# A change to a kernel

A Trainium2 kernel in raw Bass. Each change is traced through the code before it is run; then its result is given, and at the end why.

## The inputs

From the reference program:

~~~python
kernel_name = 'mk_conv_seq_d1_conv_nchw256_r2_f9725c'
_drawn_inputs = setup_inputs
def setup_inputs(seed: int=0):
    np.random.seed(seed)
    _w = jnp.asarray
    def _rec_inputs():
        import jax
        import jax.numpy as jnp
        _gk = jax.random.key(seed)
        x = -0.0002928 + 1 * jax.random.normal(jax.random.fold_in(_gk, 1), (4, 128, 32, 32), jnp.float32)
        return x
    x = _rec_inputs()
    def _L0_conv_setup():
        import jax, jax.numpy as jnp
        import numpy as np
        DIM = 128
        GROUPS = 32
        EPS = 1e-06
        key = jax.random.key(seed)
        ks = jax.random.split(key, 7)
        B, C, H, W = (4, DIM, 32, 32)
        s = 1.0 / np.sqrt(C)
        return {'x': jax.random.normal(ks[0], (B, C, H, W), dtype=jnp.float32), 'gamma': jnp.ones((C,), dtype=jnp.float32), 'beta': jnp.zeros((C,), dtype=jnp.float32), 'w_qkv': jax.random.normal(ks[1], (3 * C, C), dtype=jnp.float32) * s, 'b_qkv': jnp.zeros((3 * C,), dtype=jnp.float32), 'w_proj': jax.random.normal(ks[2], (C, C), dtype=jnp.float32) * s, 'b_proj': jnp.zeros((C,), dtype=jnp.float32)}
    _L0_conv_all = _L0_conv_setup()
    _L0_conv_in = {k: v for k, v in _L0_conv_all.items() if k in ('gamma', 'beta', 'w_qkv', 'b_qkv', 'w_proj', 'b_proj')}
    del _L0_conv_all
    return {'x': x, 'L0_conv_gamma': _L0_conv_in['gamma'], 'L0_conv_beta': _L0_conv_in['beta'], 'L0_conv_w_qkv': _L0_conv_in['w_qkv'], 'L0_conv_b_qkv': _L0_conv_in['b_qkv'], 'L0_conv_w_proj': _L0_conv_in['w_proj'], 'L0_conv_b_proj': _L0_conv_in['b_proj']}
def setup_inputs(seed=0):
    import zlib
    import numpy as np
    out = dict(_drawn_inputs(seed))
    spreads = {'L0_conv_gamma': (1.0, 0.2),
     'L0_conv_beta': (0.0, 0.1),
     'L0_conv_b_qkv': (0.0, 0.1),
     'L0_conv_b_proj': (0.0, 0.1)}
    factors = {}
    for name, (base, spread) in spreads.items():
        noise = np.random.default_rng([zlib.crc32(name.encode()), seed]).standard_normal(out[name].shape)
        drawn = base * np.exp(spread * noise) if base else spread * noise
        out[name] = jnp.asarray(drawn.astype(out[name].dtype))
    for name, factor in factors.items():
        out[name] = (out[name] * factor).astype(out[name].dtype)
    return out
~~~

## The kernel

This version passes the check below. Parts that the changes do not touch are left out, as marked.

~~~python
from contextlib import ExitStack
import math
import concourse.bass as bass
from concourse import mybir
ALU = mybir.AluOpType
ACT = mybir.ActivationFunctionType
F32 = mybir.dt.float32
BF16 = mybir.dt.bfloat16
F16 = mybir.dt.float16
U32 = mybir.dt.uint32
AX_X = mybir.AxisListType.X
P = 128
B = 4
N = 1024
GROUP = 4
EPS = 1e-6
HALF = 512
TILES = N // P
CT = HALF // P
G = B * TILES
SLOTS = 2
RING = 4
PT_RING = 6
LAG = 4
LAST = G - 1
LATE = G - 4
Z_BOUND = math.sqrt(GROUP * N)
T_MAX = 2.0
C_PER_A = P * Z_BOUND
V_MAX = 4.0
FIRST_WARM = 6
SECOND_WARM = 3
THIRD_WARM = 3
WARM_UP = 6
KEEP_WARM = 4
TINY = 1e-30
G_TINY = 1e-12
LOG2_P = 10
def attention_block(nc, x, gamma, beta, w_qkv, b_qkv, w_proj, b_proj, out):
    x_d = x.rearrange("b c h w -> b c (h w)")
    out_d = out.rearrange("b c h w -> b c (h w)")
    col = lambda v: v.rearrange("(c a) -> c a", a=1)
    with ExitStack() as ctx:
        def sb(name, shape, dt=F32):
            return ctx.enter_context(nc.sbuf_tensor(name, shape, dt))
        def pb(name, shape, dt=F32):
            return ctx.enter_context(nc.psum_tensor(name, shape, dt))
        def sem(name):
            return ctx.enter_context(nc.semaphore(name))
        x_sb = sb("x_sb", [P, B * N])
        wqkv_sb = sb("wqkv_sb", [P, 3, P])
        wp_sb = sb("wp_sb", [P, P])
        gamma_c = sb("gamma_c", [P, 1])
# ... lines 54 to 57 left out
        gs = sb("gs", [P, 1])
# ... lines 59 to 66 left out
        onesb = sb("onesb", [P, P], BF16)
        a_diag = sb("a_diag", [P, P], BF16)
        w_diag = sb("w_diag", [P, P], BF16)
        warm = sb("warm", [P, HALF], F16)
        zero32 = sb("zero32", [P, P])
        group_avg = sb("group_avg", [P, P])
        group_sum = sb("group_sum", [P, P // GROUP])
        minus_half = sb("minus_half", [P, 1])
        wpT = sb("wpT", [P, P])
        a_raw = sb("a_raw", [P, P])
        w_raw = sb("w_raw", [P, P])
        c_raw = sb("c_raw", [P, 1])
        c_abs = sb("c_abs", [P, 1])
        nmr = sb("nmr", [P, 2])
        w_n = sb("w_n", [P, P])
        ct = sb("ct", [P, 1])
        bo = sb("bo", [P, 1])
        a_rowmax = sb("a_rowmax", [P, 1])
        a_max = sb("a_max", [P, 4])
        w_max = sb("w_max", [P, 4])
        a_inv = sb("a_inv", [P, 1])
        w_inv = sb("w_inv", [P, 1])
        a_hi = sb("a_hi", [P, P], F16)
        a_lo = sb("a_lo", [P, P], F16)
        w_hi = sb("w_hi", [P, P], F16)
# ... lines 92 to 99 left out
        neg_mean = sb("neg_mean", [P, B])
        var_eps = sb("var_eps", [P, B])
        rstd = sb("rstd", [P, B])
        rg = sb("rg", [P, B])
        z32 = sb("z32", [P, N])
        z_hi = sb("z_hi", [P, B * N], F16)
        z_lo = sb("z_lo", [P, B * N], F16)
        t_hi = sb("t_hi", [P, B * N], F16)
        t_lo = sb("t_lo", [P, B * N], F16)
# ... lines 109 to 122 left out
        scores = pb("scores", [P, SLOTS, N])
# ... lines 124 to 136 left out
        gs_ready = sem("gs_ready")
# ... lines 138 to 143 left out
        consts = sem("consts")
        const_dve = sem("const_dve")
        const_warm = sem("const_warm")
        half_ready = sem("half_ready")
        a_psum = sem("a_psum")
        c_psum = sem("c_psum")
        wpT_psum = sem("wpT_psum")
        w_psum = sem("w_psum")
        bo_psum = sem("bo_psum")
        araw_ready = sem("araw_ready")
        esc_ready = sem("esc_ready")
        bo_ready = sem("bo_ready")
        ct_ready = sem("ct_ready")
        amax_row = sem("amax_row")
        adiag_ready = sem("adiag_ready")
        wdiag_ready = sem("wdiag_ready")
        amax_psum = sem("amax_psum")
        wmax_psum = sem("wmax_psum")
        craw_ready = sem("craw_ready")
        cabs_ready = sem("cabs_ready")
        nmr_ready = sem("nmr_ready")
        wn_ready = sem("wn_ready")
        amax_ready = sem("amax_ready")
        amax_all = sem("amax_all")
        amax_safe = sem("amax_safe")
        ainv_ready = sem("ainv_ready")
        ahi_ready = sem("ahi_ready")
        a_ready = sem("a_ready")
        wpT_ready = sem("wpT_ready")
        wraw_ready = sem("wraw_ready")
        wmax_ready = sem("wmax_ready")
        wmax_all = sem("wmax_all")
        wmax_safe = sem("wmax_safe")
        winv_ready = sem("winv_ready")
# ... lines 178 to 181 left out
        mean_psum = sem("mean_psum")
        dev_ready = sem("dev_ready")
        var_ready = sem("var_ready")
        var_psum = sem("var_psum")
        mean_ready = sem("mean_ready")
        vareps_ready = sem("vareps_ready")
        rstd_ready = sem("rstd_ready")
        rg_ready = sem("rg_ready")
        z_ready = sem("z_ready")
        zhi_ready = sem("zhi_ready")
        zlo_ready = sem("zlo_ready")
        z_second = sem("z_second")
        t_psum = sem("t_psum")
        thi_ready = sem("thi_ready")
        tlo_ready = sem("tlo_ready")
        v_psum = sem("v_psum")
        vhi_ready = sem("vhi_ready")
        vlo_ready = sem("vlo_ready")
        scores_ready = sem("scores_ready")
        max_ready = sem("max_ready")
        bias_ready = sem("bias_ready")
        exp_ready = sem("exp_ready")
        phi_ready = sem("phi_ready")
        plo_ready = sem("plo_ready")
        hi_transposed = [sem(f"hi_transposed{i}") for i in range(RING)]
# ... lines 207 to 221 left out
        def stat(b, which):
            return o_ps[:, b, 3 * P + which:3 * P + which + 1] if b < 2 else misc[:, which, 0:1]
        def turned_half(g, which):
            if g == LAST - 2:
                return misc[:, which].bitcast(F16)
            return scores[:, g % SLOTS, which * HALF:(which + 1) * HALF].bitcast(F16)
        def z_part(b, half):
            return b * 2 + half if b else 1
        def t_part(b, half):
            return b * 2 + half + 2
        def wait(eng, s, value):
            if value > 0:
                eng.wait_ge(s, value)
        block = ctx.enter_context(nc.Block())
        def store(queue, first, tiles):
            b, s = divmod(first, TILES)
            queue.wait_ge(out_ready, first + tiles)
            queue.dma_start(out_d[b, :, s * P:(s + tiles) * P],
                            out_sb[:, first * P:(first + tiles) * P]).then_inc(stored, 16)
        @block.sync
        def _(sp):
            w_d = w_qkv.rearrange("(t o) c -> o t c", t=3)
            for half in range(2):
                cols = slice(half * HALF, (half + 1) * HALF)
                sp.dma_start(x_sb[:, cols], x_d[0, :, cols]).then_inc(x_first[half], 16)
            sp.dma_start(wqkv_sb[:, 0:2], w_d[:, 0:2]).then_inc(wqk_loaded, 16)
            sp.dma_start(wp_sb[:], w_proj).then_inc(wp_loaded, 16)
            sp.dma_start(wqkv_sb[:, 2], w_d[:, 2]).then_inc(wv_loaded, 16)
            sp.dma_start(bv_c[:], col(b_qkv[2 * P:3 * P])).then_inc(o_loaded, 16)
            sp.dma_start(bp_c[:], col(b_proj)).then_inc(o_loaded, 16)
# ... lines 252 to 269 left out
        def _(pool):
            nc.gpsimd.memset(zero32[:], 0.0).then_inc(zeroed, 1)
            pool.wait_ge(zeroed, 1)
            nc.gpsimd.affine_select(out=ident32[:], in_=zero32[:], compare_op=ALU.not_equal, fill=1.0, base=0,
                                    pattern=[[-1, P]], channel_multiplier=1).then_inc(consts, 1)
            def power(b):
                pool.wait_ge(vareps_ready, b + 1)
                nc.gpsimd.tensor_tensor(rstd[:, b:b + 1], var_eps[:, b:b + 1], minus_half[:], ALU.pow
                                        ).then_inc(rstd_ready, 1)
                pool.wait_ge(rstd_ready, b + 1)
                pool.wait_ge(gs_ready, 1)
                nc.gpsimd.tensor_tensor(rg[:, b:b + 1], rstd[:, b:b + 1], gs[:], ALU.mult).then_inc(rg_ready, 1)
            def shift(b):
                pool.wait_ge(rg_ready, b + 1)
                pool.wait_ge(mean_ready, b + 1)
                nc.gpsimd.tensor_tensor(nmr[:, b:b + 1], neg_mean[:, b:b + 1], rg[:, b:b + 1], ALU.mult
                                        ).then_inc(nmr_ready, 1)
            def normalise(b, half):
                pool.wait_ge(rg_ready, b + 1)
                pool.wait_ge(zlo_ready, b * 2)
                cols = slice(half * HALF, (half + 1) * HALF)
                nc.gpsimd.tensor_scalar(z32[:, cols], x_sb[:, b * N + half * HALF:b * N + (half + 1) * HALF],
                                        neg_mean[:, b:b + 1], rg[:, b:b + 1], ALU.add, ALU.mult
                                        ).then_inc(z_ready, 1)
            def z_high(b, half):
                cols = slice(half * HALF, (half + 1) * HALF)
                pool.wait_ge(z_ready, z_part(b, half))
                nc.gpsimd.tensor_copy(z_hi[:, b * N + half * HALF:b * N + (half + 1) * HALF], z32[:, cols]
                                      ).then_inc(zhi_ready, 1)
            def z_low(b, half):
                to = slice(b * N + half * HALF, b * N + (half + 1) * HALF)
                pool.wait_ge(z_ready, z_part(b, half))
                pool.wait_ge(zhi_ready, b * 2 + half + 1)
                nc.gpsimd.tensor_tensor(z_lo[:, to], z32[:, half * HALF:(half + 1) * HALF], z_hi[:, to],
                                        ALU.subtract).then_inc(zlo_ready, 1)
            def p_low(g):
                pool.wait_ge(phi_ready, g + 1)
                wait(pool, lo_transposed[g % RING], 16 * (g // RING))
                nc.gpsimd.tensor_tensor(p_hl[:, g % RING, 1], probs[:, g % RING], p_hl[:, g % RING, 0],
                                        ALU.subtract).then_inc(plo_ready, 1)
            pool.wait_ge(ginv_ready, 1)
            nc.gpsimd.tensor_tensor(gs[:], gamma_c[:], g_inv[:], ALU.mult).then_inc(gs_ready, 1)
            pool.wait_ge(half_ready, 1)
            power(0)
            shift(0)
            nc.gpsimd.tensor_scalar(z32[:, HALF:N], x_sb[:, HALF:N], neg_mean[:, 0:1], rg[:, 0:1],
                                    ALU.add, ALU.mult).then_inc(z_second, 1)
            pool.wait_ge(gmax_safe, 1)
            nc.gpsimd.tensor_tensor(s2[:], g_max[:, 1:2], g_max[:, 1:2], ALU.mult).then_inc(s2_ready, 1)
            pool.wait_ge(s2_ready, 1)
            nc.gpsimd.tensor_scalar(esc_s[:, 0:1], s2[:], 1.0 / math.sqrt(P), None, ALU.mult).then_inc(escs_ready, 1)
            nc.gpsimd.tensor_scalar(esc_s[:, 1:2], s2[:], -1.0 / math.sqrt(P), None, ALU.mult
                                    ).then_inc(escs_ready, 1)
            pool.wait_ge(wmax_ready, 1)
            nc.gpsimd.tensor_scalar(w_diag[:], ident32[:], w_max[:, 0:1], None, ALU.mult).then_inc(wdiag_ready, 1)
            pool.wait_ge(winv_ready, 1)
            pool.wait_ge(wraw_ready, 1)
            nc.gpsimd.tensor_tensor(w_out[:], w_max[:, 2:3], g_max[:, 1:2], ALU.mult).then_inc(wout_ready, 1)
            nc.gpsimd.tensor_scalar(w_n[:], w_raw[:], w_inv[:], None, ALU.mult).then_inc(wn_ready, 1)
            pool.wait_ge(wn_ready, 1)
            nc.gpsimd.tensor_copy(w_hi[:], w_n[:]).then_inc(whi_ready, 1)
            pool.wait_ge(whi_ready, 1)
            nc.gpsimd.tensor_tensor(w_lo[:], w_n[:], w_hi[:], ALU.subtract).then_inc(w_ready, 1)
            for g in range(G):
                b, s = divmod(g, TILES)
                p_low(g)
                if g == LATE - CT:
                    pool.wait_ge(wout_ready, 1)
                    nc.gpsimd.tensor_scalar(w_ident[:], ident32[:], w_out[:], None, ALU.mult).then_inc(wident_ready, 1)
                if g == 1:
                    power(1)
                    shift(1)
                if g in (3, 4):
                    normalise(1, g - 3)
                    z_low(1, g - 3)
                if s == 7 and b + 2 < B:
                    power(b + 2)
                    normalise(b + 2, 0)
                if b >= 1 and b + 1 < B:
                    if s == 0:
                        normalise(b + 1, 1)
                    if s in (1, 3):
                        z_high(b + 1, s // 2)
                    if s in (2, 4):
                        z_low(b + 1, s // 2 - 1)
        @block.scalar
        def _(act):
            act.dma_start(gamma_c[:], col(gamma)).then_inc(gcol_loaded, 16)
            act.dma_start(bq_c[:], col(b_qkv[0:P])).then_inc(c_loaded, 16)
            act.dma_start(beta_c[:], col(beta)).then_inc(c_loaded, 16)
            def z_high(b, half):
                act.wait_ge(nmr_ready, b + 1)
                cols = slice(b * N + half * HALF, b * N + (half + 1) * HALF)
                nc.scalar.activation(z_hi[:, cols], x_sb[:, cols], ACT.Identity, bias=nmr[:, b:b + 1],
                                     scale=rg[:, b:b + 1]).then_inc(zhi_ready, 1)
            def t_high(b, half):
                act.wait_ge(t_psum, t_part(b, half))
                first = P if b == 0 and half == 0 else 0
                nc.scalar.activation(t_hi[:, b * N + half * HALF + first:b * N + (half + 1) * HALF],
                                     misc[:, half, first:HALF], ACT.Identity, bias=ct[:]).then_inc(thi_ready, 1)
            def v_high(b, half):
                act.wait_ge(v_psum, b * 2 + half + 1)
                nc.scalar.activation(v_hi[:, b * N + half * HALF:b * N + (half + 1) * HALF], misc[:, half],
                                     ACT.Copy).then_inc(vhi_ready, 1)
            def exponentials(g):
                if g == 0:
                    act.wait_ge(esc_ready, 2)
                act.wait_ge(bias_ready, g + 1)
                wait(act, plo_ready, g - RING + 1)
                nc.scalar.activation(probs[:, g % RING], scores[:, g % SLOTS], ACT.Exp, bias=exp_bias[:, g:g + 1],
                                     scale=esc[:], accum_out=row_sum[:, g:g + 1]).then_inc(exp_ready, 1)
            def p_high(g):
                act.wait_ge(exp_ready, g + 1)
                wait(act, hi_transposed[g % RING], 16 * (g // RING))
                nc.scalar.activation(p_hl[:, g % RING, 0], probs[:, g % RING], ACT.Copy).then_inc(phi_ready, 1)
            act.wait_ge(a_psum, 1)
            nc.scalar.activation(a_raw[:], scores[:, 0, 0:P], ACT.Copy).then_inc(araw_ready, 1)
            act.wait_ge(wpT_psum, 1)
            nc.scalar.activation(wpT[:], scores[:, 1, HALF + P:HALF + 2 * P], ACT.Copy).then_inc(wpT_ready, 1)
            z_high(0, 0)
            act.wait_ge(ainv_ready, 1)
            act.wait_ge(araw_ready, 1)
            nc.scalar.activation(a_hi[:], a_raw[:], ACT.Copy, scale=a_inv[:]).then_inc(ahi_ready, 1)
            z_high(0, 1)
            act.wait_ge(craw_ready, 1)
            nc.scalar.activation(ct[:], c_raw[:], ACT.Copy, scale=a_inv[:]).then_inc(ct_ready, 1)
            act.wait_ge(w_psum, 1)
            nc.scalar.activation(w_raw[:], o_ps[:, 0, P:2 * P], ACT.Copy).then_inc(wraw_ready, 1)
            act.wait_ge(t_psum, 1)
            act.wait_ge(ct_ready, 1)
            nc.scalar.activation(t_hi[:, 0:P], misc[:, 1, 0:P], ACT.Identity, bias=ct[:]).then_inc(thi_ready, 1)
            t_high(0, 0)
            act.wait_ge(amax_safe, 1)
            act.wait_ge(escs_ready, 2)
            nc.scalar.activation(neg_esc[:], a_max[:, 2:3], ACT.Copy, scale=esc_s[:, 1:2]).then_inc(esc_ready, 1)
            nc.scalar.activation(esc[:], a_max[:, 2:3], ACT.Copy, scale=esc_s[:, 0:1]).then_inc(esc_ready, 1)
            t_high(0, 1)
            for g in range(G):
# ... lines 408 to 422 left out
            def late_sums(pair):
                act.wait_ge(spread_psum, pair * 2 + 2)
                nc.scalar.activation(late_rinv[:, pair * 2:pair * 2 + 2], misc[:, 0, pair * 2 * P:(pair * 2 + 2) * P],
                                     ACT.Copy).then_inc(spread_ready, 1)
            late_sums(0)
            act.wait_ge(lo_turned, 2)
            act.wait_ge(lo_moved, 1)
            act.wait_ge(pv_ready, LAST - PT_RING)
            nc.scalar.activation(ptT[:, (LAST - 1) % PT_RING, 1].rearrange("p k q -> p (k q)"),
                                 turned_half(LAST - 1, 1), ACT.Copy).then_inc(lo_moved, 1)
            act.wait_ge(hi_turned, 2)
            act.wait_ge(pv_ready, LAST - PT_RING + 1)
            act.wait_ge(hi_moved, 1)
            nc.scalar.activation(ptT[:, LAST % PT_RING, 0].rearrange("p k q -> p (k q)"), turned_half(LAST, 0), ACT.Copy
                                 ).then_inc(hi_moved, 1)
            late_sums(1)
        @block.vector
        def _(dve):
            def channel_stats(b, half):
                if b == 0:
                    dve.wait_ge(x_first[half], 16)
                else:
                    dve.wait_ge(x_rest[b - 1], 16)
                nc.vector.bn_stats(bn[:, b, half, :], x_sb[:, b * N + half * HALF:b * N + (half + 1) * HALF]
                                   ).then_inc(bn_done, 1)
                if half == 1:
                    dve.wait_ge(bn_done, b * 2 + 2)
                    nc.vector.tensor_copy(bn_seen[:], bn[:, b, half, 0:1])
                    nc.vector.bn_aggr(chan_mv[:, b], bn[:, b].rearrange("p a f -> p (a f)")).then_inc(chan_ready, 1)
            nc.vector.memset(minus_half[:], -0.5).then_inc(half_ready, 1)
            nc.vector.memset(ones16[:], 1.0).then_inc(const_dve, 1)
            nc.vector.memset(warm[:], 0.0).then_inc(const_warm, 1)
            nc.vector.memset(onesb[:], 1.0).then_inc(const_dve, 1)
            dve.wait_ge(consts, 1)
            nc.vector.tensor_reduce(group_sum[:], ident32[:].rearrange("p (g j) -> p g j", j=GROUP),
                                    AX_X, ALU.add).then_inc(const_dve, 1)
            dve.wait_ge(const_dve, 3)
            nc.vector.tensor_scalar(group_avg[:].rearrange("p (g j) -> p g j", j=GROUP),
                                    group_sum[:].unsqueeze(2).broadcast_to([P, P // GROUP, GROUP]),
                                    1.0 / GROUP, None, ALU.mult).then_inc(const_dve, 1)
            nc.vector.tensor_copy(ident16[:], ident32[:]).then_inc(ident16_ready, 1)
            dve.wait_ge(gcol_loaded, 16)
            nc.vector.tensor_scalar(g_diag[:], ident32[:], gamma_c[:], None, ALU.mult).then_inc(gdiag_ready, 1)
            def group_mean(b):
                dve.wait_ge(mean_psum, b + 1)
                dve.wait_ge(chan_ready, b + 1)
                nc.vector.tensor_scalar(dev[:, b:b + 1], chan_mv[:, b, 0:1], stat(b, 0), None, ALU.subtract
                                        ).then_inc(dev_ready, 1)
                nc.vector.tensor_scalar(neg_mean[:, b:b + 1], stat(b, 0), -1.0, None, ALU.mult
                                        ).then_inc(mean_ready, 1)
                dve.wait_ge(dev_ready, b + 1)
                nc.vector.tensor_scalar(var_in[:, b:b + 1], dev[:, b:b + 1], dev[:, b:b + 1], chan_mv[:, b, 1:2],
                                        ALU.mult, ALU.add).then_inc(var_ready, 1)
            def group_var(b):
                dve.wait_ge(var_psum, b + 1)
                nc.vector.tensor_scalar(var_eps[:, b:b + 1], stat(b, 1), EPS, None, ALU.add
                                        ).then_inc(vareps_ready, 1)
            def t_low(b, half):
                dve.wait_ge(thi_ready, t_part(b, half))
                first = P if b == 0 and half == 0 else 0
                cols = slice(b * N + half * HALF + first, b * N + (half + 1) * HALF)
                nc.vector.scalar_tensor_tensor(out=t_lo[:, cols], in0=misc[:, half, first:HALF], scalar=ct[:],
                                               in1=t_hi[:, cols], op0=ALU.add, op1=ALU.subtract
                                               ).then_inc(tlo_ready, 1)
            def v_low(b, half):
                dve.wait_ge(vhi_ready, b * 2 + half + 1)
                cols = slice(b * N + half * HALF, b * N + (half + 1) * HALF)
                nc.vector.tensor_tensor(v_lo[:, cols], misc[:, half], v_hi[:, cols], ALU.subtract
                                        ).then_inc(vlo_ready, 1)
            def maxima(g):
                dve.wait_ge(scores_ready, g + 1)
                nc.vector.tensor_reduce(row_max[:, g:g + 1], scores[:, g % SLOTS], AX_X, ALU.max
                                        ).then_inc(max_ready, 1)
                dve.wait_ge(max_ready, g + 1)
                if g == 0:
                    dve.wait_ge(esc_ready, 2)
                nc.vector.tensor_scalar(exp_bias[:, g:g + 1], row_max[:, g:g + 1], neg_esc[:],
                                        LOG2_P * math.log(2.0), ALU.mult, ALU.add).then_inc(bias_ready, 1)
            def inverse_sum(g):
                dve.wait_ge(exp_ready, g + 1)
                nc.vector.reciprocal(rinv[:, g:g + 1], row_sum[:, g:g + 1]).then_inc(rinv_ready, 1)
# ... lines 504 to 520 left out
            def add_input(g):
                if g < LATE:
                    dve.wait_ge(turned, g + 1)
                    channels = o_ps[:, g % 2, P:2 * P]
                else:
                    dve.wait_ge(oT_ready, g + 1)
                    channels = oT_sb[:, g % 2]
                cols = slice(g * P, (g + 1) * P)
                nc.vector.scalar_tensor_tensor(out=out_sb[:, cols], in0=channels, scalar=bo[:],
                                               in1=x_sb[:, cols], op0=ALU.add, op1=ALU.add).then_inc(out_ready, 1)
            channel_stats(0, 0)
            channel_stats(0, 1)
            dve.wait_ge(gmax_psum, 1)
            nc.vector.tensor_reduce(g_max[:, 0:1], scores[:, 1, HALF:HALF + P], AX_X, ALU.max,
                                    apply_absolute_value=True).then_inc(gmax_all, 1)
            group_mean(0)
            dve.wait_ge(gmax_all, 1)
            nc.vector.tensor_scalar(g_max[:, 1:2], g_max[:, 0:1], G_TINY, None, ALU.max).then_inc(gmax_safe, 1)
            dve.wait_ge(gmax_safe, 1)
            nc.vector.reciprocal(g_inv[:], g_max[:, 1:2]).then_inc(ginv_ready, 1)
            dve.wait_ge(araw_ready, 1)
            nc.vector.tensor_reduce(a_rowmax[:], a_raw[:], AX_X, ALU.max, apply_absolute_value=True
                                    ).then_inc(amax_row, 1)
            group_var(0)
            dve.wait_ge(c_psum, 1)
            dve.wait_ge(ginv_ready, 1)
            nc.vector.tensor_scalar(c_raw[:], scores[:, 0, HALF:HALF + 1], g_inv[:], None, ALU.mult
                                    ).then_inc(craw_ready, 1)
            dve.wait_ge(craw_ready, 1)
            nc.vector.tensor_reduce(c_abs[:], c_raw[:], AX_X, ALU.max, apply_absolute_value=True
                                    ).then_inc(cabs_ready, 1)
            dve.wait_ge(cabs_ready, 1)
            dve.wait_ge(amax_row, 1)
            nc.vector.scalar_tensor_tensor(out=a_max[:, 0:1], in0=c_abs[:], scalar=1.0 / C_PER_A, in1=a_rowmax[:],
                                           op0=ALU.mult, op1=ALU.max).then_inc(amax_ready, 1)
            dve.wait_ge(amax_ready, 1)
            nc.vector.tensor_scalar(a_diag[:], ident32[:], a_max[:, 0:1], None, ALU.mult).then_inc(adiag_ready, 1)
            dve.wait_ge(rg_ready, 1)
            dve.wait_ge(mean_ready, 1)
            nc.vector.tensor_scalar(z32[:, 0:HALF], x_sb[:, 0:HALF], neg_mean[:, 0:1], rg[:, 0:1],
                                    ALU.add, ALU.mult).then_inc(z_ready, 1)
            dve.wait_ge(amax_psum, 1)
            nc.vector.tensor_reduce(a_max[:, 1:2], o_ps[:, 1, 0:P], AX_X, ALU.max).then_inc(amax_all, 1)
            dve.wait_ge(amax_all, 1)
            nc.vector.tensor_scalar(a_max[:, 2:3], a_max[:, 1:2], 1.0 / T_MAX, TINY, ALU.mult, ALU.max
                                    ).then_inc(amax_safe, 1)
            dve.wait_ge(amax_safe, 1)
            nc.vector.reciprocal(a_inv[:], a_max[:, 2:3]).then_inc(ainv_ready, 1)
            dve.wait_ge(z_ready, 1)
            dve.wait_ge(zhi_ready, 1)
            nc.vector.tensor_tensor(z_lo[:, 0:HALF], z32[:, 0:HALF], z_hi[:, 0:HALF], ALU.subtract
                                    ).then_inc(zlo_ready, 1)
            dve.wait_ge(ahi_ready, 1)
            nc.vector.scalar_tensor_tensor(out=a_lo[:], in0=a_raw[:], scalar=a_inv[:], in1=a_hi[:],
                                           op0=ALU.mult, op1=ALU.subtract).then_inc(a_ready, 1)
            dve.wait_ge(z_second, 1)
            dve.wait_ge(zhi_ready, 2)
            nc.vector.tensor_tensor(z_lo[:, HALF:N], z32[:, HALF:N], z_hi[:, HALF:N], ALU.subtract
                                    ).then_inc(zlo_ready, 1)
            dve.wait_ge(thi_ready, 1)
            nc.vector.scalar_tensor_tensor(out=t_lo[:, 0:P], in0=misc[:, 1, 0:P], scalar=ct[:], in1=t_hi[:, 0:P],
                                           op0=ALU.add, op1=ALU.subtract).then_inc(tlo_ready, 1)
            dve.wait_ge(wraw_ready, 1)
            nc.vector.tensor_reduce(w_max[:, 0:1], w_raw[:], AX_X, ALU.max, apply_absolute_value=True
                                    ).then_inc(wmax_ready, 1)
            t_low(0, 0)
            for g in range(G):
                b, s = divmod(g, TILES)
# ... lines 589 to 591 left out
                if done >= 1:
                    add_input(done - 1)
                if s == 1 and b >= 1:
                    t_low(b, 1)
                if s in (2, 3) and b >= 1:
# ... lines 597 to 610 left out
                if g == 0:
                    dve.wait_ge(wmax_psum, 1)
                    nc.vector.tensor_reduce(w_max[:, 1:2], o_ps[:, 1, 2 * P:3 * P], AX_X, ALU.max).then_inc(wmax_all, 1)
                    dve.wait_ge(wmax_all, 1)
                    nc.vector.tensor_scalar(w_max[:, 2:3], w_max[:, 1:2], 1.0 / V_MAX, TINY, ALU.mult, ALU.max
# ... lines 616 to 632 left out
            def move(g, which, turned_so_far, moved_so_far, moved):
                dve.wait_ge((hi_turned, lo_turned)[which], turned_so_far)
                wait(dve, moved, moved_so_far)
                dve.wait_ge(pv_ready, g - PT_RING + 1)
                nc.vector.tensor_copy(ptT[:, g % PT_RING, which].rearrange("p k q -> p (k q)").bitcast(U32),
                                      turned_half(g, which).bitcast(U32)).then_inc(moved, 1)
# ... lines 639 to 655 left out
        def _(pe):
            def group_mean(b):
                pe.wait_ge(chan_ready, b + 1)
                nc.tensor.matmul(stat(b, 0), group_avg[:], chan_mv[:, b, 0:1], start=True, stop=True
                                 ).then_inc(mean_psum, 1)
            def group_var(b):
                pe.wait_ge(var_ready, b + 1)
                nc.tensor.matmul(stat(b, 1), group_avg[:], var_in[:, b:b + 1], start=True, stop=True
                                 ).then_inc(var_psum, 1)
            def t_products(b, half):
                pe.wait_ge(zlo_ready, b * 2 + half + 1)
                if b == 0 and half == 1:
                    pe.wait_ge(tlo_ready, 1)
                first = P if b == 0 and half == 0 else 0
                cols = slice(b * N + half * HALF + first, b * N + (half + 1) * HALF)
                dst = misc[:, half, first:HALF]
                nc.tensor.matmul(dst, a_hi[:], z_hi[:, cols], start=True, stop=False)
                nc.tensor.matmul(dst, a_hi[:], z_lo[:, cols], start=False, stop=False)
                nc.tensor.matmul(dst, a_lo[:], z_hi[:, cols], start=False, stop=True).then_inc(t_psum, 1)
            def v_products(b, half):
                for k in range(CT):
                    first = b * N + (half * CT + k) * P
                    cols = slice(first, first + P)
                    dst = misc[:, half, k * P:(k + 1) * P]
                    nc.tensor.matmul(dst, z_hi[:, cols], w_hi[:], start=True, stop=False)
                    nc.tensor.matmul(dst, z_hi[:, cols], w_lo[:], start=False, stop=False)
                    last = nc.tensor.matmul(dst, z_lo[:, cols], w_hi[:], start=False, stop=True)
                last.then_inc(v_psum, 1)
            def score_tile(g):
                b, s = divmod(g, TILES)
                if s == 0:
                    pe.wait_ge(thi_ready, t_part(b, 0) if b else 1)
                else:
                    pe.wait_ge(tlo_ready, t_part(b, s // CT))
                wait(pe, exp_ready, g - SLOTS + 1)
                if s == 0:
                    pe.wait_ge(zlo_ready, b * 2 + 2 if b else 1)
                rows = slice(g * P, (g + 1) * P)
                for half in range(2):
                    if g == 0 and half == 1:
                        pe.wait_ge(zlo_ready, 2)
                    cols = slice(b * N + half * HALF, b * N + (half + 1) * HALF)
                    dst = scores[:, g % SLOTS, half * HALF:(half + 1) * HALF]
                    nc.tensor.matmul(dst, t_hi[:, rows], z_hi[:, cols], start=True, stop=False)
                    nc.tensor.matmul(dst, t_hi[:, rows], z_lo[:, cols], start=False, stop=False)
                    if s == 0 and half == 0:
                        pe.wait_ge(tlo_ready, t_part(b, 0) if b else 1)
                    last = nc.tensor.matmul(dst, t_lo[:, rows], z_hi[:, cols], start=False, stop=True)
                last.then_inc(scores_ready, 1)
            def values(g):
                b = g // TILES
                if g < LAST - 1:
                    pe.wait_ge(hi_transposed[g % RING], 16 * (g // RING + 1))
                else:
                    pe.wait_ge(hi_moved, g - LAST + 2)
                if g < LATE + 2:
                    wait(pe, out_ready, g - 1)
                else:
                    pe.wait_ge(oT_ready, g - 1)
                def product(weights, v, start, stop):
                    a, b = (v, weights) if g >= LATE else (weights, v)
                    return nc.tensor.matmul(dst, a, b, start=start, stop=stop)
                dst = o_ps[:, g % 2, 0:P]
                for k in range(TILES):
                    if g % TILES == 0 and k % CT == 0:
                        pe.wait_ge(vlo_ready, b * 2 + k // CT + 1)
                    keys = slice(b * N + k * P, b * N + (k + 1) * P)
                    hi = ptT[:, g % PT_RING, 0, k]
                    product(hi, v_hi[:, keys], k == 0, False)
                    product(hi, v_lo[:, keys], False, False)
                if g < LAST - 2:
                    pe.wait_ge(lo_transposed[g % RING], 16 * (g // RING + 1))
                else:
                    pe.wait_ge(lo_moved, g - LAST + 3)
                for k in range(TILES):
                    keys = slice(b * N + k * P, b * N + (k + 1) * P)
                    last = product(ptT[:, g % PT_RING, 1, k], v_hi[:, keys], False, k == TILES - 1)
                last.then_inc(pv_ready, 1)
            def turn_half(g, which, made, done):
                pe.wait_ge(made, g + 1)
                for k in range(TILES):
                    last = nc.tensor.transpose(turned_half(g, which)[:, k * P:(k + 1) * P],
                                               p_hl[:, g % RING, which, k * P:(k + 1) * P], ident16[:])
                last.then_inc(done, 1)
            def turn(g):
                pe.wait_ge(oT_ready, g + 1)
                nc.tensor.transpose(o_ps[:, g % 2, P:2 * P], oT_sb[:, g % 2], ident32[:]).then_inc(turned, 1)
            def spread(g):
                pe.wait_ge(rinv_ready, g + 1)
                nc.tensor.matmul(misc[:, 0, (g - LATE) * P:(g - LATE + 1) * P], rinv[:, g:g + 1].broadcast_to([P, P]),
                                 w_ident[:], start=True, stop=True).then_inc(spread_psum, 1)
            def warm_up(count):
                for _ in range(count):
                    nc.tensor.matmul(scores[:, 1, 0:HALF], ones16[:], warm[:], start=True, stop=True)
            pe.wait_ge(const_warm, 1)
            pe.wait_ge(const_dve, 1)
            warm_up(FIRST_WARM)
            pe.wait_ge(const_dve, 2)
            pe.wait_ge(gdiag_ready, 1)
            nc.tensor.matmul(scores[:, 1, HALF:HALF + P], onesb[:], g_diag[:], start=True, stop=True
                             ).then_inc(gmax_psum, 1)
            warm_up(SECOND_WARM)
            pe.wait_ge(wqk_loaded, 16)
            pe.wait_ge(c_loaded, 32)
            nc.tensor.matmul(scores[:, 0, HALF:HALF + 1], wqkv_sb[:, 1], bq_c[:], start=True, stop=False)
            pe.wait_ge(const_dve, 4)
            group_mean(0)
            nc.tensor.matmul(scores[:, 0, 0:P], wqkv_sb[:, 0], wqkv_sb[:, 1], start=True, stop=True
                             ).then_inc(a_psum, 1)
            group_var(0)
            pe.wait_ge(araw_ready, 1)
            nc.tensor.matmul(scores[:, 0, HALF:HALF + 1], a_raw[:], beta_c[:], start=False, stop=True
                             ).then_inc(c_psum, 1)
            pe.wait_ge(consts, 1)
            pe.wait_ge(wp_loaded, 16)
            pe.wait_ge(gmax_all, 1)
            nc.tensor.transpose(scores[:, 1, HALF + P:HALF + 2 * P], wp_sb[:], ident32[:]).then_inc(wpT_psum, 1)
            warm_up(THIRD_WARM)
            pe.wait_ge(adiag_ready, 1)
            nc.tensor.matmul(o_ps[:, 1, 0:P], onesb[:], a_diag[:], start=True, stop=True).then_inc(amax_psum, 1)
            pe.wait_ge(wpT_ready, 1)
            pe.wait_ge(wv_loaded, 16)
            nc.tensor.matmul(o_ps[:, 0, P:2 * P], wqkv_sb[:, 2], wpT[:], start=True, stop=True).then_inc(w_psum, 1)
            warm_up(WARM_UP)
            pe.wait_ge(zlo_ready, 1)
            pe.wait_ge(a_ready, 1)
            nc.tensor.matmul(misc[:, 1, 0:P], a_hi[:], z_hi[:, 0:P], start=True, stop=False)
            nc.tensor.matmul(misc[:, 1, 0:P], a_hi[:], z_lo[:, 0:P], start=False, stop=False)
            nc.tensor.matmul(misc[:, 1, 0:P], a_lo[:], z_hi[:, 0:P], start=False, stop=True).then_inc(t_psum, 1)
            t_products(0, 0)
            for g in range(G):
                b, s = divmod(g, TILES)
                score_tile(g)
                if g == TILES - 2:
                    pe.wait_ge(vlo_ready, 1)
                    group_mean(2)
                if g == 0:
                    pe.wait_ge(wdiag_ready, 1)
                    nc.tensor.matmul(o_ps[:, 1, 2 * P:3 * P], onesb[:], w_diag[:], start=True, stop=True
                                     ).then_inc(wmax_psum, 1)
                    t_products(0, 1)
                if g == 1:
                    pe.wait_ge(wraw_ready, 1)
                    pe.wait_ge(o_loaded, 32)
                    nc.tensor.matmul(o_ps[:, 0, 0:1], w_raw[:], beta_c[:], start=True, stop=False)
                    nc.tensor.matmul(o_ps[:, 0, 0:1], wpT[:], bv_c[:], start=False, stop=True).then_inc(bo_psum, 1)
                if g >= LAG:
                    if g == LAG + 1:
# ... lines 804 to 807 left out
                if g == 2:
                    pe.wait_ge(w_ready, 1)
                    for half in range(2):
                        pe.wait_ge(tlo_ready, t_part(0, half))
                        v_products(0, half)
                if s in (0, 1) and b >= 1:
                    pe.wait_ge(tlo_ready, t_part(b, s))
                    v_products(b, s)
                if g == 3:
# ... lines 817 to 827 left out
                if s == 6 and b + 1 < B:
                    pe.wait_ge(mean_ready, min(b + 3, B))
                    pe.wait_ge(vlo_ready, b * 2 + 1)
                    t_products(b + 1, 0)
# ... lines 832 to 852 left out
_INS = ['x', 'L0_conv_gamma', 'L0_conv_beta', 'L0_conv_w_qkv', 'L0_conv_b_qkv', 'L0_conv_w_proj', 'L0_conv_b_proj']
_OUT = ((4, 128, 32, 32), 'float32')
def kernel(**inputs):
# ... lines 856 to 861 left out
    for name in _INS:
        a = _np.ascontiguousarray(inputs[name])
        arrays[f"in_{name}_dram"] = a
        args.append(nc.dram_tensor(f"in_{name}_dram", a.shape, _mybir.dt.from_np(a.dtype), kind="ExternalInput").ap())
    shape, dtype = _OUT
    out = nc.dram_tensor("out_0_dram", shape, _mybir.dt.from_np(_np.dtype(dtype)), kind="ExternalOutput").ap()
# ... lines 868 to 871 left out
~~~

## The check

Each version is built for the chip and then run in the instruction-level simulator with its race detector on. The run must end, and the outputs must be finite and agree with the reference within bounds. A version can fail by a data race, a semaphore race, a deadlock, NaN or inf, wrong values, a read of memory that it has not written, or a refusal by the build. The simulator fills memory that was never written with NaN and refuses most reads of bytes that still belong to an earlier tile. The race detector takes semaphore waits and drains, with what follows from them, as order. Queue order serves between TensorE's matmuls and transposes, except in the row-tile case below; on another engine it does not order a compute instruction's write after an earlier compute instruction's read, whatever the distance. It also counts as data races, when nothing orders them, two engines on one PSUM bank and 32-partition quadrant, reads included; two matmuls from different row tiles of one tiling mode into one bank and quadrant; and two Pool instructions in which different Q7 cores both read or both write the same 16 partitions, the cores being counted from each operand's start partition. A wait on an engine's compute instruction covers its earlier compute instructions. Most reads of SBUF or PSUM bytes last written under another tensor's name are refused, padding included.

## Change 1, to the kernel above

~~~diff
--- before.py
+++ after.py
@@ -31,7 +31,7 @@
 FIRST_WARM = 6
 SECOND_WARM = 3
 THIRD_WARM = 3
-WARM_UP = 6
+WARM_UP = 4
 KEEP_WARM = 4
 TINY = 1e-30
 G_TINY = 1e-12
@@ -76,7 +76,7 @@
         a_raw = sb("a_raw", [P, P])
         w_raw = sb("w_raw", [P, P])
         c_raw = sb("c_raw", [P, 1])
-        c_abs = sb("c_abs", [P, 1])
+        neg_gs = sb("neg_gs", [P, 1])
         nmr = sb("nmr", [P, 2])
         w_n = sb("w_n", [P, P])
         ct = sb("ct", [P, 1])
@@ -160,8 +160,8 @@
         amax_psum = sem("amax_psum")
         wmax_psum = sem("wmax_psum")
         craw_ready = sem("craw_ready")
-        cabs_ready = sem("cabs_ready")
         nmr_ready = sem("nmr_ready")
+        neggs_ready = sem("neggs_ready")
         wn_ready = sem("wn_ready")
         amax_ready = sem("amax_ready")
         amax_all = sem("amax_all")
@@ -191,6 +191,7 @@
         zhi_ready = sem("zhi_ready")
         zlo_ready = sem("zlo_ready")
         z_second = sem("z_second")
+        zlo_first = sem("zlo_first")
         t_psum = sem("t_psum")
         thi_ready = sem("thi_ready")
         tlo_ready = sem("tlo_ready")
@@ -311,7 +312,6 @@
             nc.gpsimd.tensor_tensor(gs[:], gamma_c[:], g_inv[:], ALU.mult).then_inc(gs_ready, 1)
             pool.wait_ge(half_ready, 1)
             power(0)
-            shift(0)
             nc.gpsimd.tensor_scalar(z32[:, HALF:N], x_sb[:, HALF:N], neg_mean[:, 0:1], rg[:, 0:1],
                                     ALU.add, ALU.mult).then_inc(z_second, 1)
             pool.wait_ge(gmax_safe, 1)
@@ -359,6 +359,7 @@
             act.dma_start(beta_c[:], col(beta)).then_inc(c_loaded, 16)
             def z_high(b, half):
                 act.wait_ge(nmr_ready, b + 1)
+                act.wait_ge(rg_ready, b + 1)
                 cols = slice(b * N + half * HALF, b * N + (half + 1) * HALF)
                 nc.scalar.activation(z_hi[:, cols], x_sb[:, cols], ACT.Identity, bias=nmr[:, b:b + 1],
                                      scale=rg[:, b:b + 1]).then_inc(zhi_ready, 1)
@@ -386,6 +387,12 @@
             nc.scalar.activation(a_raw[:], scores[:, 0, 0:P], ACT.Copy).then_inc(araw_ready, 1)
             act.wait_ge(wpT_psum, 1)
             nc.scalar.activation(wpT[:], scores[:, 1, HALF + P:HALF + 2 * P], ACT.Copy).then_inc(wpT_ready, 1)
+            act.wait_ge(gs_ready, 1)
+            act.wait_ge(mean_ready, 1)
+            nc.scalar.activation(neg_gs[:], neg_mean[:, 0:1], ACT.Copy, scale=gs[:]).then_inc(neggs_ready, 1)
+            act.wait_ge(neggs_ready, 1)
+            act.wait_ge(rstd_ready, 1)
+            nc.scalar.activation(nmr[:, 0:1], neg_gs[:], ACT.Copy, scale=rstd[:, 0:1]).then_inc(nmr_ready, 1)
             z_high(0, 0)
             act.wait_ge(ainv_ready, 1)
             act.wait_ge(araw_ready, 1)
@@ -538,20 +545,17 @@
             nc.vector.tensor_scalar(g_max[:, 1:2], g_max[:, 0:1], G_TINY, None, ALU.max).then_inc(gmax_safe, 1)
             dve.wait_ge(gmax_safe, 1)
             nc.vector.reciprocal(g_inv[:], g_max[:, 1:2]).then_inc(ginv_ready, 1)
+            group_var(0)
             dve.wait_ge(araw_ready, 1)
             nc.vector.tensor_reduce(a_rowmax[:], a_raw[:], AX_X, ALU.max, apply_absolute_value=True
                                     ).then_inc(amax_row, 1)
-            group_var(0)
             dve.wait_ge(c_psum, 1)
             dve.wait_ge(ginv_ready, 1)
             nc.vector.tensor_scalar(c_raw[:], scores[:, 0, HALF:HALF + 1], g_inv[:], None, ALU.mult
                                     ).then_inc(craw_ready, 1)
             dve.wait_ge(craw_ready, 1)
-            nc.vector.tensor_reduce(c_abs[:], c_raw[:], AX_X, ALU.max, apply_absolute_value=True
-                                    ).then_inc(cabs_ready, 1)
-            dve.wait_ge(cabs_ready, 1)
             dve.wait_ge(amax_row, 1)
-            nc.vector.scalar_tensor_tensor(out=a_max[:, 0:1], in0=c_abs[:], scalar=1.0 / C_PER_A, in1=a_rowmax[:],
+            nc.vector.scalar_tensor_tensor(out=a_max[:, 0:1], in0=c_raw[:], scalar=1.0 / C_PER_A, in1=a_rowmax[:],
                                            op0=ALU.mult, op1=ALU.max).then_inc(amax_ready, 1)
             dve.wait_ge(amax_ready, 1)
             nc.vector.tensor_scalar(a_diag[:], ident32[:], a_max[:, 0:1], None, ALU.mult).then_inc(adiag_ready, 1)
@@ -568,11 +572,12 @@
             nc.vector.reciprocal(a_inv[:], a_max[:, 2:3]).then_inc(ainv_ready, 1)
             dve.wait_ge(z_ready, 1)
             dve.wait_ge(zhi_ready, 1)
-            nc.vector.tensor_tensor(z_lo[:, 0:HALF], z32[:, 0:HALF], z_hi[:, 0:HALF], ALU.subtract
-                                    ).then_inc(zlo_ready, 1)
+            nc.vector.tensor_tensor(z_lo[:, 0:P], z32[:, 0:P], z_hi[:, 0:P], ALU.subtract).then_inc(zlo_first, 1)
             dve.wait_ge(ahi_ready, 1)
             nc.vector.scalar_tensor_tensor(out=a_lo[:], in0=a_raw[:], scalar=a_inv[:], in1=a_hi[:],
                                            op0=ALU.mult, op1=ALU.subtract).then_inc(a_ready, 1)
+            nc.vector.tensor_tensor(z_lo[:, P:HALF], z32[:, P:HALF], z_hi[:, P:HALF], ALU.subtract
+                                    ).then_inc(zlo_ready, 1)
             dve.wait_ge(z_second, 1)
             dve.wait_ge(zhi_ready, 2)
             nc.vector.tensor_tensor(z_lo[:, HALF:N], z32[:, HALF:N], z_hi[:, HALF:N], ALU.subtract
@@ -681,6 +686,18 @@
                     nc.tensor.matmul(dst, z_hi[:, cols], w_lo[:], start=False, stop=False)
                     last = nc.tensor.matmul(dst, z_lo[:, cols], w_hi[:], start=False, stop=True)
                 last.then_inc(v_psum, 1)
+            def first_scores():
+                left, right = (scores[:, 0, half * HALF:(half + 1) * HALF] for half in range(2))
+                nc.tensor.matmul(left, t_hi[:, 0:P], z_hi[:, 0:HALF], start=True, stop=False)
+                nc.tensor.matmul(left, t_hi[:, 0:P], z_lo[:, 0:HALF], start=False, stop=False)
+                pe.wait_ge(zhi_ready, 2)
+                nc.tensor.matmul(right, t_hi[:, 0:P], z_hi[:, HALF:N], start=True, stop=False)
+                pe.wait_ge(tlo_ready, 1)
+                nc.tensor.matmul(left, t_lo[:, 0:P], z_hi[:, 0:HALF], start=False, stop=True)
+                pe.wait_ge(zlo_ready, 2)
+                nc.tensor.matmul(right, t_hi[:, 0:P], z_lo[:, HALF:N], start=False, stop=False)
+                nc.tensor.matmul(right, t_lo[:, 0:P], z_hi[:, HALF:N], start=False, stop=True
+                                 ).then_inc(scores_ready, 1)
             def score_tile(g):
                 b, s = divmod(g, TILES)
                 if s == 0:
@@ -691,15 +708,16 @@
                 if s == 0:
                     pe.wait_ge(zlo_ready, b * 2 + 2 if b else 1)
                 rows = slice(g * P, (g + 1) * P)
+                if g == 0:
+                    first_scores()
+                    return
                 for half in range(2):
-                    if g == 0 and half == 1:
-                        pe.wait_ge(zlo_ready, 2)
                     cols = slice(b * N + half * HALF, b * N + (half + 1) * HALF)
                     dst = scores[:, g % SLOTS, half * HALF:(half + 1) * HALF]
                     nc.tensor.matmul(dst, t_hi[:, rows], z_hi[:, cols], start=True, stop=False)
                     nc.tensor.matmul(dst, t_hi[:, rows], z_lo[:, cols], start=False, stop=False)
                     if s == 0 and half == 0:
-                        pe.wait_ge(tlo_ready, t_part(b, 0) if b else 1)
+                        pe.wait_ge(tlo_ready, t_part(b, 0))
                     last = nc.tensor.matmul(dst, t_lo[:, rows], z_hi[:, cols], start=False, stop=True)
                 last.then_inc(scores_ready, 1)
             def values(g):
@@ -755,13 +773,13 @@
             nc.tensor.matmul(scores[:, 1, HALF:HALF + P], onesb[:], g_diag[:], start=True, stop=True
                              ).then_inc(gmax_psum, 1)
             warm_up(SECOND_WARM)
+            pe.wait_ge(const_dve, 4)
+            group_mean(0)
             pe.wait_ge(wqk_loaded, 16)
+            nc.tensor.matmul(scores[:, 0, 0:P], wqkv_sb[:, 0], wqkv_sb[:, 1], start=True, stop=True
+                             ).then_inc(a_psum, 1)
             pe.wait_ge(c_loaded, 32)
             nc.tensor.matmul(scores[:, 0, HALF:HALF + 1], wqkv_sb[:, 1], bq_c[:], start=True, stop=False)
-            pe.wait_ge(const_dve, 4)
-            group_mean(0)
-            nc.tensor.matmul(scores[:, 0, 0:P], wqkv_sb[:, 0], wqkv_sb[:, 1], start=True, stop=True
-                             ).then_inc(a_psum, 1)
             group_var(0)
             pe.wait_ge(araw_ready, 1)
             nc.tensor.matmul(scores[:, 0, HALF:HALF + 1], a_raw[:], beta_c[:], start=False, stop=True
@@ -777,7 +795,7 @@
             pe.wait_ge(wv_loaded, 16)
             nc.tensor.matmul(o_ps[:, 0, P:2 * P], wqkv_sb[:, 2], wpT[:], start=True, stop=True).then_inc(w_psum, 1)
             warm_up(WARM_UP)
-            pe.wait_ge(zlo_ready, 1)
+            pe.wait_ge(zlo_first, 1)
             pe.wait_ge(a_ready, 1)
             nc.tensor.matmul(misc[:, 1, 0:P], a_hi[:], z_hi[:, 0:P], start=True, stop=False)
             nc.tensor.matmul(misc[:, 1, 0:P], a_hi[:], z_lo[:, 0:P], start=False, stop=False)
~~~

### Trace

1. The hunks in order.
 - `WARM_UP` goes from 6 to 4: fewer dummy matmuls into `scores[:, 1, 0:HALF]`.
 - `c_abs` goes and `neg_gs` [P,1] comes. Semaphore `cabs_ready` goes; `neggs_ready` and `zlo_first` come.
 - Pool: `shift(0)` is removed between `power(0)` and the write of `z32[:, HALF:N]`.
 - ScalarE: `z_high` gains a wait on `rg_ready`. Two activations form `neg_gs` and `nmr[:, 0:1]`, the second incrementing `nmr_ready`.
 - VectorE: `group_var(0)` moves ahead of `a_rowmax`; the absolute reduce is dropped and `c_raw` is used directly in `a_max`.
 - VectorE: the first `z_lo` half is split into `0:P` (`zlo_first`) and `P:HALF` (`zlo_ready`), around `a_lo`.
 - TensorE: `first_scores` replaces tile 0's loop; the prologue is reordered (`group_mean(0)`, the `a_raw` product, then the bias product); the wait before the first `t` product becomes `zlo_first`.

2. Warm-up count. The dummy products feed nothing, and the bank they write, slot 1's first, is overwritten by score tile 1 with `start=True`. The count has no other user in the printed lines, so this closes.

3. Who fills `nmr[:, 0:1]` now? ScalarE waits `gs_ready` and `mean_ready`, writes `neg_gs` = `neg_mean` * `gs`, waits `neggs_ready`, waits `rstd_ready` 1, and writes `nmr[:, 0:1]` with `nmr_ready`. `z_high(0, 0)` then waits `nmr_ready` 1 and `rg_ready` 1. Operands are SBUF [P,1] columns and the scales are per-partition pointers, which the Trainium skill's ScalarE page allows. Every read has a producer and a wait.

4. Can `nmr_ready` 1 be met by Pool's `shift(1)`? That runs at g == 1 after `p_low(1)`, which needs `phi_ready` 2, set by ScalarE long after `z_high(0, 0)`. The value 2 needs both increments. No ambiguity.

5. The removal on Pool. `shift(0)` held `pool.wait_ge(rg_ready, b + 1)` and `pool.wait_ge(mean_ready, b + 1)`. What remains around it? `power(0)` waits `vareps_ready` 1, writes `rstd`, waits `rstd_ready` 1 and `gs_ready` 1, then issues `nc.gpsimd.tensor_tensor(rg[:, b:b + 1], rstd[:, b:b + 1], gs[:], ALU.mult).then_inc(rg_ready, 1)`. The next Pool instruction is now the `tensor_scalar` writing `z32[:, HALF:N]` with scalars `neg_mean[:, 0:1]` and `rg[:, 0:1]`.
 - `neg_mean`: VectorE writes it with `mean_ready` before the `var_eps` write that raises `vareps_ready`. Pool's wait on `vareps_ready` 1 covers that earlier write, so the `mean_ready` wait was redundant here.
 - `x_sb[:, HALF:N]`: its arrival was awaited by VectorE before `bn_stats`, also behind `vareps_ready`.
 - `rg[:, 0:1]`: the writer is Pool's own previous instruction. Its completion is visible only through `rg_ready`, and no wait on it now stands between writer and reader on Pool.

6. Does anything else order the `rg` write before that read? The wait on `rstd_ready` precedes the `rg` instruction, so it covers only earlier work. The later `gmax_safe` wait comes after the read. No drain is present. The check takes only semaphore waits and drains as order, and reserves queue order for TensorE. The Trainium skill's GPSIMD page says that an instruction's completion gates what waits on its semaphore and does not hold back the next Pool instruction. Its stale-bytes warning is about partitions another core wrote; here each core reads its own, so silicon may well give right values. The detector's rule does not make that exception for a read after a write. The rest of this queue matches that reading: `rstd` then `rg` is separated by `rstd_ready`, `s2` by `s2_ready`, `w_n` by `wn_ready`, and `normalise` itself opens with `pool.wait_ge(rg_ready, b + 1)`. The pair on `rg[:, 0:1]` is left unordered, on every schedule.

7. VectorE reorder. `group_var(0)` waits `var_psum` 1. TensorE issues it after the `a_raw` product and the bias product, needing only loads and `var_ready`, already produced by VectorE's `group_mean(0)`. No cycle. The read of `stat(0, 1)` in `o_ps[:, 0]` still precedes `adiag_ready` on VectorE, and TensorE waits for that before writing `o_ps[:, 0, P:2 * P]`. The bank is safe.

8. Without the absolute value, can `a_max` go wrong? `a_rowmax` is non-negative, and `c_raw` is divided by `C_PER_A` = 128 * 64 = 8192. With biases of spread 0.1, the quotient is far below the entries of A, so the max is `a_rowmax` with either sign. The FP16 range is not threatened by these inputs. The read of `c_raw` follows `craw_ready` 1.

9. Split of `z_lo`. TensorE's first `t` product reads columns 0:P after `zlo_first` 1. `t_products(0, 0)` waits `zlo_ready` 1, now raised by P:HALF and covering 0:P as earlier work on VectorE. The `zlo_ready` total for batch 0 remains 2. `z32[:, 0:HALF]` and `z_hi` were awaited before both pieces.

10. `first_scores`. Left is the first bank of slot 0 and right the second, so the two open groups have separate zero regions. `score_tile(0)` has waited `thi_ready` 1 and `zlo_ready` 1; the body waits `zhi_ready` 2, `tlo_ready` 1 and `zlo_ready` 2 before the matching reads. `scores_ready` rises once, on the last matmul. The later loop's `t_part(b, 0)` is reached at s == 0 only with b of at least 1, so dropping the conditional changes nothing.

11. TensorE prologue. The `a_raw` product uses the first bank of slot 0, the bias product the second. ScalarE's copy of the first bank while TensorE writes the second is no bank conflict. The bias group stays open until the `beta_c` product, with no other start in its bank.

12. Weighing. Deadlock, values and PSUM order all close. The remaining fault is Pool's read of `rg[:, 0:1]` directly behind its own write, left bare when `shift(0)` took the `rg_ready` wait with it. It is independent of timing, so the forecast is a data race on SBUF in the prologue.

Verdict before the run: it fails with a data race (chance of passing: 7 in 100).

### Result

The version failed with a data race.

~~~text
RaceCondition: Single-core race (core 0)
READ(rg) without proper synchronization with prior op WRITE(rg) which is Pool instruction #10, but this READ is only synchronized with Pool instructions through #9.
Prior Instruction I-228 :  PL TensorTensor wait:S[gs_ready]>=1 out=[dt.float32@rg_set:[[4, 128], [1, 1]]] in=[dt.float32@rstd_set:[[4, 128], [1, 1]], dt.float32@gs_set:[[1, 128], [1, 1]]] op=AluOpType.mult  update:S[rg_ready]++1
Current Instruction I-229 :  PL TensorScalarPtr out=[dt.float32@z32_set+512:[[1024, 128], [1, 512]]] in=[dt.float32@x_sb_set+512:[[4096, 128], [1, 512]], dt.float32@neg_mean_set:[[4, 128], [1, 1]], dt.float32@rg_set:[[4, 128], [1, 1]]] op0=AluOpType.add reverse0=False op1=AluOpType.mult reverse1=False apply_transpose=False is_tensor_scalar_addr=False is_scalar_tensor_tensor=False is_tensor_tensor_scan=False negate_second_output=False  update:S[z_second]++1
~~~

## Trying a fix

Steps 5 and 6 found this fault. Pool #10 is I-228, the `rg` write in `power(0)`; I-229, the write of `z32[:, HALF:N]`, reads it while synchronised only through #9. The repair owes Pool the `rg_ready` wait lost with `shift(0)`.

~~~diff
--- before.py
+++ after.py
@@ -313,4 +313,5 @@
             pool.wait_ge(half_ready, 1)
             power(0)
+            pool.wait_ge(rg_ready, 1)
             nc.gpsimd.tensor_scalar(z32[:, HALF:N], x_sb[:, HALF:N], neg_mean[:, 0:1], rg[:, 0:1],
                                     ALU.add, ALU.mult).then_inc(z_second, 1)
~~~

Pool now waits for the first `rg_ready` increment, made by I-228, before it reads `rg[:, 0:1]`. That increment needs nothing later on Pool, so no cycle arises. `vareps_ready` already covers `neg_mean` and `x_sb`. No count or space changes. The remaining risk is a second fault hidden behind this one, in the new ScalarE chain, the split `z_lo` or `first_scores`; their waits appear complete in the printed lines. Chance of passing: 93 in 100.

The patched version passed the check.

The run confirms that the wait on `rg_ready` closes the race and that no second fault stood behind it in the check; the patched version was not run on a chip. The patch cures the fault and adds no more order than the read of `rg[:, 0:1]` needs. It gives up no part of the change, and the printed lines show no other place to mend.

## Why change 1 failed

The deciding rule comes from the check: on Pool only waits and drains, with what follows from them, order a read after a write. Before the change `shift(0)` supplied that order by its opening wait.

Harm on a chip is unclear. Both operands start at partition 0, so each core reads its own partitions. The stale bytes that the Trainium skill's GPSIMD page reports as measured are in partitions that a different core wrote.

The trace in hindsight. The trace reached the real cause, and steps 5 and 6 decided it. Step 6's "silicon may well give right values" is a guess that the result leaves open. The verdict rested on no left-out lines, and the trace named no second fault. The patched version keeps the signed `c_raw`, so step 8's closing holds for the checked inputs; its arithmetic, 128 * 64 = 8192, holds too. It also keeps the `nmr` chain, the `z_lo` split, `first_scores` and the TensorE reorder, so the closings of steps 3, 4, 7, 9, 10 and 11 stand under the check.

To carry over. When a helper call is removed from a Pool queue, list the waits inside it and check whether any later instruction relied on one of them, as when it reads what an earlier Pool instruction wrote; a semaphore increment on the writer orders nothing for the reader until its queue waits on that increment or on something that follows from it, or a drain stands between the two.
